# A change to a kernel

A Trainium2 kernel in raw Bass. Each change is traced through the code before it is run; then its result is given, and at the end why.

## The inputs

From the reference program:

~~~python
kernel_name = 'mk_gnn_preln_d4_gnn_r64_3d1b52'
~~~

The reference program's inputs, by name, type and shape:

~~~text
x: float32 [100000, 64]
src: int32 [50000]
dst: int32 [50000]
edge_attr_64: float32 [50000, 64]
L0_gnn_W3: float32 [128, 64]
L0_gnn_b3: float32 [128]
L0_gnn_W4: float32 [64, 128]
L0_gnn_b4: float32 [64]
L1_gnn_W: float32 [64, 64]
L1_gnn_b: float32 [64]
L1_gnn_eps: float32 []
L2_gnn_attn_w: float32 [1, 128]
L2_gnn_temp: float32 [9]
~~~

## The kernel

This version passes the check below. Parts that the changes do not touch are left out, as marked.

~~~python
_N, _E, _D = 100000, 50000, 64
def _build(nc, x, src, dst, edge_attr, W3, b3, W4, b4, W1, b1, eps, attn_w, temp, out):
    import math
    from contextlib import ExitStack
    import concourse.bass as bass
    from concourse import mybir
    f32, f16, i32 = mybir.dt.float32, mybir.dt.float16, mybir.dt.int32
    ALU = mybir.AluOpType
    ACT = mybir.ActivationFunctionType
    AXX = mybir.AxisListType.X
    ds = bass.ds
    P = 128
    N, E, D = _N, _E, _D
    HID = W3.shape[0]
    CH = 14
    NCH = 28
    COLS = CH * NCH
    EP = P * COLS
# ... lines 19 to 22 left out
    XC = COLS + 2
    AW = D + 3
    REG = EP + 1
# ... lines 26 to 37 left out
    K3 = 10
# ... lines 39 to 41 left out
    with ctx:
        def sb(name, shape, dt=f32):
            return ctx.enter_context(nc.sbuf_tensor(name, shape, dt))
        def sem(name):
            return ctx.enter_context(nc.semaphore(name))
# ... lines 47 to 52 left out
        tab_e = dram("tab_e", [N + REG, D])
        alt_d = dram("alt_d", [REG, AW])
        alt_e = dram("alt_e", [REG, D])
        raw = dram("raw", [EP, D])
        attr = dram("attr", [EP, D])
# ... lines 58 to 63 left out
        X = sb("X", [P, XC, D])
        colS = sb("colS", [P, COLS])
        mx = sb("mx", [P, COLS])
        dst_gat = sb("dst_gat", [P, COLS], i32)
        eidx = sb("eidx", [P, COLS], i32)
        dst_out = sb("dst_out", [P, COLS], i32)
# ... lines 70 to 73 left out
        cont = sb("cont", [P, COLS])
# ... lines 75 to 78 left out
        after = sb("after", [P, COLS])
        tend = sb("tend", [P, COLS])
        dinv = sb("dinv", [P, XC])
        dnorm = sb("dnorm", [P, XC])
        snE = sb("snE", [P, COLS])
# ... lines 84 to 86 left out
        tmpB = sb("tmpB", [P, COLS])
# ... lines 88 to 92 left out
        base = sb("base", [P, 1])
# ... lines 94 to 98 left out
        WI = sb("WI", [1, 16], i32)
        WB = sb("WB", [P, 16])
# ... lines 101 to 120 left out
        mixb = sb("mixb", [P, K3 + 1])
        wk = sb("wk", [P, 1])
        lneps = sb("lneps", [P, 1])
        zrow = sb("zrow", [1, AW])
        G = sb("G", [P, 2, CH, AW])
        idxs = sb("idxs", [P, 2, CH], i32)
# ... lines 127 to 131 left out
        SL = 2 * CH * D
        shared = sb("shared", [P, 2 * SL + 4 * P])
# ... lines 134 to 138 left out
        carry = sb("carry", [P, AW])
# ... lines 140 to 143 left out
        rowsA = sb("rowsA", [P, CH, D])
# ... lines 145 to 149 left out
        chn = sb("chn", [P, 4, CH])
# ... lines 151 to 156 left out
        tcar = sb("tcar", [P, AW])
        oidx = sb("oidx", [P, CH], i32)
        ok = sb("ok", [P, 1])
# ... lines 160 to 166 stand in the diff
        IT = sb("IT", [P, P])
        MF = sb("MF", [P, P + 1])
        mrep = sb("mrep", [P, AW])
        row = sb("row", [1, 2, P + 1])
        fm = sb("fm", [P, 8])
        flat = X[:, :, :].rearrange("p a b -> p (a b)")
# ... lines 173 to 175 left out
        dst0, next0, prev0, src0 = (early(k).bitcast(i32) for k in range(4))
        cont0, goes0, place0, after0, hm, tm, HT, clsadd, at0 = (early(k) for k in range(4, 13))
        placeI, end0, hi0, lo0 = (early(k).bitcast(i32) for k in range(13, 17))
# ... lines 179 to 196 left out
        edge_slot = [spare[:, :, :], G[:, 1, :, 0:D]]
        dead_rows = [shared[:, n * CH * D:(n + 1) * CH * D].rearrange("p (j f) -> p j f", f=D) for n in range(4)]
# ... lines 199 to 204 left out
        TR = ctx.enter_context(nc.psum_tensor("TR", [P, 1024], f32))
        HP = ctx.enter_context(nc.psum_tensor("HP", [P, 4, 512], f32))
        TR1 = ctx.enter_context(nc.psum_tensor("TR1", [P, 1024], f32))
# ... lines 208 to 215 left out
        dve_step = sem("dve_step")
        pool_step = sem("pool_step")
# ... lines 218 to 246 left out
        gathered3 = [sem("gathered3_0"), sem("gathered3_1")]
        used = [sem("used0"), sem("used1")]
        raw_ready = sem("raw_ready")
        raw_stored = [sem("raw_stored0"), sem("raw_stored1")]
# ... lines 251 to 253 left out
        edges_gathered = [sem("edges_gathered0"), sem("edges_gathered1")]
        edges_stored = [sem("edges_stored0"), sem("edges_stored1")]
# ... lines 256 to 280 left out
        step_done = sem("step_done")
        final_ready = sem("final_ready")
        final_stored = sem("final_stored")
        zeros_ready = sem("zeros_ready")
        zeros_stored = sem("zeros_stored")
        dead_gathered = sem("dead_gathered")
        early_ready = sem("early_ready")
        early_stored = sem("early_stored")
        class Reached:
            def __init__(self, eng, name, start=0):
                self.eng, self.reg = eng, eng.alloc_register(name)
                eng.reg_mov(self.reg, start)
            def more(self, n):
                self.eng.reg_add(self.reg, self.reg, n)
                return self.reg
            def skip(self, n):
                self.eng.reg_add(self.reg, self.reg, n)
        FIRST = 1
        sp_waited, pool_waited, pe_waited = sem("sp_waited"), sem("pool_waited"), sem("pe_waited")
        def cols(t, c, n=CH):
            return t[:, ds(c * n, n)]
        def seats(table, first, c):
            return table[first:first + EP, :].rearrange("(p j) f -> p j f", p=P)[:, ds(c * CH, CH), :]
        def nodes(table, first):
            return table[ds(first, TILE), :].rearrange("(p j) f -> p j f", p=P)
        def wide(t, n=D):
            return t.unsqueeze(2).to_broadcast([t.shape[0], t.shape[1], n])
        def flat_rows(t, R):
            return t.unsqueeze(1).to_broadcast([P, R, t.shape[1]])
        TILES = [t * TILE for t in range(NT - 1)] + [N - TILE]
        TR_OF = [TR, TR1]
# ... lines 312 to 318 stand in the diff
        DURING = [7, 3, 2, 1, 1]
        PAIRS = NT // 2 - 1
        block = ctx.enter_context(nc.Block())
        @block.sync
        def _(sp):
            r_used = [Reached(sp, f"sp_used{s}", FIRST) for s in (0, 1)]
# ... lines 325 to 331 left out
            for t, v in ((b4b, b4), (b1b, b1), (tempb, temp)):
                sp.dma_start(t[:, :], v.unsqueeze(0).to_broadcast([P, t.shape[1]])).then_inc(loaded, 16)
            sp.dma_start(eps1[:, :], eps.unsqueeze(0).to_broadcast([P, 1])).then_inc(loaded, 16)
            sp.dma_start(attn[:, :], attn_w.to_broadcast([P, 2 * D])).then_inc(loaded, 16)
# ... lines 336 to 350 left out
            def load_tiles(first, last):
                with sp.Fori(first, last) as i:
                    for s in (0, 1):
                        sp.wait_ge(x_free[s], r_xf[s].reg)
                        sp.sem_inc(sp_waited, 1)
# ... lines 356 to 365 left out
            for s in (0, 1):
                sp.wait_ge(x_free[s], r_xf[s].reg)
                sp.sem_inc(sp_waited, 1)
                r_xf[s].skip(1)
                sp.dma_start(xin[:, s, :, :], nodes(x, TILES[NT - 2 + s])).then_inc(x_loaded[s], 16)
            sp.wait_ge(widths_ready, 1)
            for n in range(5):
# ... lines 373 to 378 stand in the diff
                sp.wait_ge(out_stored[s], FIRST + 16 * NT // 2)
                sp.sem_inc(sp_waited, 1)
            sp.wait_ge(widest_ready, 1)
            sp.dma_start(widest, fr[0:5, 6:7]).then_inc(widest_stored, 16)
            sp.wait_ge(widest_stored, 16)
            sp.dma_start(WB[:, 2:7], widest.rearrange("a o -> o a").to_broadcast([P, 5])).then_inc(widest_loaded, 16)
            r_fs = Reached(sp, "sp_fs")
            r_st = {k: Reached(sp, f"sp_stored_{k}", FIRST) for k in "bc"}
            for k, t in (("a", tab_a), ("b", tab_b), ("c", tab_c)):
                if k == "c":
                    sp.wait_ge(attr_stored[0], 16 * MID)
                    sp.wait_ge(attr_stored[1], 16 * MID)
                    sp.wait_ge(edges_stored[0], 16 * EDGES)
                    sp.wait_ge(edges_stored[1], 16 * EDGES)
# ... lines 393 to 397 left out
                sp.sem_inc(sp_waited, 1)
                sp.wait_ge(f_stored, r_fs.more(16))
                sp.sem_inc(sp_waited, 1)
                with sp.Fori(0, NCH // 2) as i:
                    for s in (0, 1):
                        c = 2 * i + s
                        sp.wait_ge(used[s], r_used[s].reg)
                        sp.sem_inc(sp_waited, 1)
                        r_used[s].skip(1)
                        sp.dma_start(own[:, s, :, :], seats(t, N, c)).then_inc(own_loaded[s], 16)
                        if k == "c":
                            sp.dma_start(ea[:, s, :, :], seats(attr, 0, c)).then_inc(ea_loaded[s], 16)
        @block.gpsimd
        def _(pool):
            r_step = Reached(pool, "pool_steps")
            r_used = [Reached(pool, f"pool_used{s}", FIRST) for s in (0, 1)]
            r_raw = [Reached(pool, f"pool_raw{s}", FIRST) for s in (0, 1)]
            r_lk = [Reached(pool, f"pool_lk{s}") for s in (0, 1)]
# ... lines 416 to 423 left out
            pool.reg_mov(zero, 0)
            def last_row(table):
                pool.reg_add(bound, zero, table.shape[0] - 1)
# ... lines 427 to 432 left out
            pool.iota(placeI[:, :], pattern=[[1, COLS]], base=0, channel_multiplier=COLS).then_inc(pool_step, 1)
            pool.wait_ge(pool_step, r_step.more(1))
            pool.sem_inc(pool_waited, 1)
            pool.iota(p512[:, :], pattern=[[1, 1]], base=0, channel_multiplier=512).then_inc(pool_step, 1)
            pool.wait_ge(pool_step, r_step.more(1))
            pool.sem_inc(pool_waited, 1)
            pool.iota(iotaN, pattern=[[1, LOB]], base=0, channel_multiplier=LOB).then_inc(pool_step, 1)
            pool.wait_ge(pool_step, r_step.more(1))
            pool.sem_inc(pool_waited, 1)
            pool.iota(iota16[:, :], pattern=[[1, LOB]], base=0, channel_multiplier=0,
                      allow_small_or_imprecise_dtypes=True).then_inc(pool_step, 1)
            pool.wait_ge(pool_step, r_step.more(1))
            pool.sem_inc(pool_waited, 1)
            pool.memset(ident[:, :], 0.0).then_inc(pool_step, 1)
            pool.wait_ge(pool_step, r_step.more(1))
            pool.sem_inc(pool_waited, 1)
            pool.affine_select(out=ident[:, :], in_=ident[:, :], compare_op=ALU.not_equal, fill=1.0,
                               base=0, pattern=[[-1, P]], channel_multiplier=1).then_inc(pool_step, 1)
            pool.wait_ge(pool_step, r_step.more(1))
# ... lines 452 to 456 left out
            with pool.Fori(0, NCH // 2) as i:
                for s in (0, 1):
                    pool.tensor_copy(idxs[:, s, :], cols(end0, 2 * i + s))
                    pool.tensor_copy(vals[:, s, :], cols(place0, 2 * i + s)).then_inc(pool_step, 1)
                    pool.wait_ge(pool_step, r_step.more(1))
# ... lines 462 to 490 left out
            with pool.Fori(0, LEVELS + 1):
# ... lines 492 to 506 left out
                with pool.Fori(0, NCH // 2) as i:
                    with pool.If(i * (2 * CH) < short_cols):
# ... lines 509 to 515 left out
                        for s in (0, 1):
                            pool.wait_ge(looked[s], r_lk[s].more(16 * CH))
                            pool.sem_inc(pool_waited, 1)
                            pool.tensor_copy(cols(got, 2 * i + s), look[:, s, :]).then_inc(pool_step, 1)
                            pool.wait_ge(pool_step, r_step.more(1))
# ... lines 521 to 525 left out
            def attr_rows(c, first):
                pool.tensor_copy(idxs[:, 0, :], cols(eidx, c)).then_inc(pool_step, 1)
                pool.wait_ge(pool_step, r_step.more(1))
# ... lines 529 to 551 left out
            gather(X[:, FC, :], x, fidx[:, F_DST:F_DST + 1], x_gathered)
            with pool.Fori(HEAD, MID) as c:
                attr_rows(c, False)
            r_es2 = [Reached(pool, f"pool_edges{s}") for s in (0, 1)]
            def edge_rows(c, s, first=False):
                if not first:
                    pool.wait_ge(edges_stored[s], r_es2[s].more(16))
                    pool.sem_inc(pool_waited, 1)
                pool.tensor_copy(idxs[:, s, :], cols(eidx, c)).then_inc(pool_step, 1)
                pool.wait_ge(pool_step, r_step.more(1))
                pool.sem_inc(pool_waited, 1)
# ... lines 563 to 584 stand in the diff
                with pool.Fori(0, NCH // 2) as i:
                    for s in (0, 1):
                        pool.wait_ge(used[s], r_used[s].reg)
                        pool.sem_inc(pool_waited, 1)
                        r_used[s].skip(1)
                        pool.wait_ge(raw_stored[s], r_raw[s].reg)
                        pool.sem_inc(pool_waited, 1)
                        r_raw[s].skip(16)
                        pool.tensor_copy(idxs[:, s, :], cols(idx, 2 * i + s)).then_inc(pool_step, 1)
                        pool.wait_ge(pool_step, r_step.more(1))
                        pool.sem_inc(pool_waited, 1)
                        last_row(table)
                        for j in range(CH):
                            gather(G[:, s, j, 0:W], table, idxs[:, s, j:j + 1], gathered[s])
            def narrow_sweep(table, k, W, done, widths=WI):
                wide_to = pool.value_load(widths[0:1, ds(k, 1)], min_val=0, max_val=COLS)
                with pool.Fori(0, NCH // 2) as i:
                    with pool.If(i * (2 * CH) < wide_to):
                        for s in (0, 1):
                            pool.wait_ge(used[s], r_used[s].reg)
                            pool.sem_inc(pool_waited, 1)
                            r_used[s].skip(1)
                            pool.wait_ge(raw_stored[s], r_raw[s].reg)
                            pool.sem_inc(pool_waited, 1)
                            r_raw[s].skip(16)
                            pool.tensor_copy(idxs[:, s, :], cols(idxC, 2 * i + s)).then_inc(pool_step, 1)
                            pool.wait_ge(pool_step, r_step.more(1))
                            pool.sem_inc(pool_waited, 1)
                            if s == 0:
                                pool.wait_ge(f_stored, r_fs.reg)
# ... lines 615 to 618 left out
            def front_sums(table, at, last, W):
                for s in (0, 1):
                    pool.wait_ge(raw_stored[s], r_raw[s].reg)
# ... lines 622 to 625 left out
            def front_rows(table, col, frm, wait=True):
# ... lines 627 to 631 left out
                if wait:
                    pool.wait_ge(f_stored, r_fs.reg)
# ... lines 634 to 677 left out
            last_row(tab_e[0:N, :])
            for j in range(CH * K3):
                gather(dead_rows[j // CH][:, j % CH, :], tab_e[0:N, :], idxA[:, EARLY + j:EARLY + j + 1], dead_gathered)
                if j % (2 * CH) == 2 * CH - 1:
                    pool.wait_ge(dead_gathered, 16 * (j + 1))
# ... lines 683 to 685 left out
            front_rows(tab_e, F_TAB_W, rowsE[:, 0, :])
            pool.wait_ge(dense_stored["e"][0], FIRST + 16 * NT // 2)
            pool.wait_ge(dense_stored["e"][1], FIRST + 16 * NT // 2)
# ... lines 689 to 700 stand in the diff
                    pool.sem_inc(pool_waited, 1)
                last_row(out)
                for j in range(a, b):
                    scatter(out, oidx[:, j:j + 1], rowsA[:, j, :], early_stored)
            with pool.Fori(0, K3 // 2) as n:
# ... lines 706 to 713 stand in the diff
                    front_rows(to, put, FR[:, 0, 0:D], False)
                    pool.wait_ge(step_done, r_sd.more(1))
                    pool.sem_inc(pool_waited, 1)
            pool.wait_ge(final_ready, 1)
            last_row(out)
            static = range(EARLY)
            for j in static:
                scatter(out, dst_out[:, j:j + 1], X[:, j, :], final_stored)
            scatter(out, fidx[:, F_OUT:F_OUT + 1], X[:, FC, :], final_stored)
            with pool.Fori(1, K3 + 1) as k:
                again = pool.value_load(againI[0:1, ds(k, 1)], min_val=0, max_val=1)
                with pool.If(again > 0):
                    pool.tensor_copy(rowsA[:, :, :], X[:, ds(k * CH + (EARLY - CH), CH), :])
                    pool.tensor_copy(idxs[:, 0, :], dst_out[:, ds(k * CH + (EARLY - CH), CH)]).then_inc(pool_step, 1)
                    pool.wait_ge(pool_step, r_step.more(1))
                    pool.sem_inc(pool_waited, 1)
                    last_row(out)
                    for j in range(CH):
                        scatter(out, idxs[:, 0, j:j + 1], rowsA[:, j, :], early_stored)
                    pool.wait_ge(early_stored, r_es.more(16 * CH))
# ... lines 734 to 736 left out
        def _(act):
            r_var = Reached(act, "act_var")
            r_rows = Reached(act, "act_rows")
            r_raw = Reached(act, "act_raw")
# ... lines 741 to 768 left out
            def store_rows(to, frm, s):
                act.wait_ge(rows_ready, r_rows.more(1))
                act.dma_start(to, frm).then_inc(s, 16)
            def store_raw(to, s, W):
                act.wait_ge(raw_ready, r_raw.more(1))
                act.dma_start(to, G[:, s, :, 0:W]).then_inc(raw_stored[s], 16)
# ... lines 775 to 894 left out
            def step_d(table, first, k):
                wide_to = act.value_load(WI[0:1, ds(k, 1)], min_val=0, max_val=COLS)
                with act.Fori(0, NCH // 2) as i:
                    with act.If(i * (2 * CH) < wide_to):
                        for s in (0, 1):
                            exps()
                            store_raw(seats(table, first, 2 * i + s), s, AW)
# ... lines 902 to 904 left out
                nc.scalar.activation(fm[:, 6:8], fm[:, 4:6], ACT.Exp).then_inc(exp_ready, 1)
# ... lines 906 to 908 left out
            with act.Fori(0, NCH // 2) as i:
                for s in (0, 1):
                    root(CH)
# ... lines 912 to 918 stand in the diff
                            store_raw(seats(table, first, 2 * i + s), s, D)
            with act.Fori(0, K3 // 2) as n:
                step_e(alt_e, 0, 2 * n + 1)
                step_e(tab_e, N, 2 * n + 2)
        @block.tensor
        def _(pe):
# ... lines 925 to 930 left out
            def turn(rows, R, T=TR):
# ... lines 932 to 956 left out
            def linear(rows, R, T=TR, w=w1T):
                turn(rows, R, T)
                for r in range(R):
                    h = r % 2
                    at = h * 512 + r // 2 * D
# ... lines 962 to 1050 left out
        def _(dve):
# ... lines 1052 to 1059 left out
            r_gat3 = [Reached(dve, f"dve_gat3_{s}") for s in (0, 1)]
# ... lines 1061 to 1069 left out
            def nth():
                steps[0] += 1
                return steps[0]
            def fresh():
                dve.sem_clear(dve_step)
                steps[0] = 0
# ... lines 1076 to 1622 left out
            def begin():
                v.memset(carry[:, :], 0.0).then_inc(dve_step, 1)
                dve.wait_ge(dve_step, nth())
            def sums(s, W, go):
                for j in range(CH):
                    before = carry[:, 0:W] if j == 0 else G[:, s, j - 1, 0:W]
# ... lines 1629 to 1633 left out
            def chain(s, W, go):
                for j in range(CH):
                    before = carry[:, 0:W] if j == 0 else G[:, s, j - 1, 0:W]
# ... lines 1637 to 1654 left out
            def stage_b(m, o, dv, R, ready, s=None):
# ... lines 1656 to 1662 left out
                dve.wait_ge(stored["b"], r_stored["b"].reg)
# ... lines 1664 to 1666 left out
                v.tensor_tensor(rowsB[:, 0:R, :], TR[:, 0:R * D].rearrange("p (a b) -> p a b", b=D),
                                wide(dv), ALU.mult).then_inc(dve_step, 1)
# ... lines 1669 to 1671 left out
            def sums_a(c, s):
                v.tensor_copy(chn[:, 2 * s, :], cols(cont, c))
                v.tensor_copy(chn[:, 2 * s + 1, :], dinv[:, ds(c * CH, CH)]).then_inc(dve_step, 1)
# ... lines 1675 to 1681 left out
                v.tensor_tensor(mixed[s][:, :, :], mixed[s][:, :, :], wide(chn[:, 2 * s + 1, :]), ALU.mult).then_inc(dve_step, 1)
                dve.wait_ge(dve_step, nth())
                dve.sem_inc(mixed_ready, 1)
            def rows_of_b(s):
                dve.wait_ge(stored["b"], r_stored["b"].reg)
                r_stored["b"].skip(16)
                dve.wait_ge(conv_ready, r_conv.more(1))
                v.tensor_tensor(rowsB[:, :, :], TR_OF[s][:, 0:CH * D].rearrange("p (a b) -> p a b", b=D),
                                wide(chn[:, 2 * s + 1, :]), ALU.mult).then_inc(dve_step, 1)
# ... lines 1691 to 1706 left out
            dve.wait_ge(dve_step, nth())
            dve.wait_ge(widest_loaded, 16)
            v.tensor_copy(WB[:, 7:16], WB[:, 6:7].to_broadcast([P, 9])).then_inc(dve_step, 1)
            dve.wait_ge(dve_step, nth())
            v.memset(again[:, 0:1], float(COLS))
# ... lines 1712 to 1728 stand in the diff
            v.tensor_scalar(WP[:, 1:2], full[0:1, 0:1], float(COLS - EARLY), float(EARLY), ALU.mult, ALU.add)
            v.tensor_copy(againI[:, :], again[0:1, :]).then_inc(dve_step, 1)
            dve.wait_ge(dve_step, nth())
            v.tensor_scalar(again[:, :], again[:, :], float(BIG), None, ALU.mult).then_inc(dve_step, 1)
            dve.wait_ge(dve_step, nth())
            dve.wait_ge(f_stored, r_fs.more(16))
            def stage_c(m, o, dv, xr, R, ready, s=None):
                v.tensor_tensor(agg[:, 0:R, :], m, o, ALU.add).then_inc(dve_step, 1)
                dve.wait_ge(dve_step, nth())
                if s is not None:
                    dve.sem_inc(used[s], 1)
                v.tensor_tensor(agg[:, 0:R, :], agg[:, 0:R, :], wide(dv), ALU.mult).then_inc(dve_step, 1)
                dve.wait_ge(dve_step, nth())
                v.tensor_tensor(agg[:, 0:R, :], agg[:, 0:R, :], flat_rows(b4b[:, :], R), ALU.add).then_inc(dve_step, 1)
# ... lines 1743 to 1745 left out
                dve.wait_ge(stored["c"], r_stored["c"].reg)
# ... lines 1747 to 1751 left out
            with dve.Fori(0, NCH // 2) as i:
                fresh()
                for s in (0, 1):
                    c = 2 * i + s
                    v.tensor_copy(chn[:, 0, :], cols(cont, c))
                    v.tensor_copy(chn[:, 1, :], dinv[:, ds(c * CH, CH)]).then_inc(dve_step, 1)
# ... lines 1758 to 1769 left out
            def sums_c(c, s):
                g = G[:, s, :, 0:D]
                v.tensor_copy(chn[:, s, :], cols(cont, c)).then_inc(dve_step, 1)
# ... lines 1773 to 1807 left out
            v.tensor_copy(fm[:, 2:3], rowsD[:, 0, D + 1:D + 2]).then_inc(dve_step, 1)
            dve.wait_ge(dve_step, nth())
            def spread():
                v.copy_predicated(s2V[:, :], front[:, :].bitcast(i32),
                                  fm[:, 2:3].to_broadcast([P, COLS])).then_inc(dve_step, 1)
# ... lines 1813 to 1817 left out
                v.tensor_copy(fm[:, 0:1], s2E[:, 0:1]).then_inc(dve_step, 1)
# ... lines 1819 to 1827 left out
                v.tensor_copy(fm[:, 1:2], MI[:, 128:129]).then_inc(dve_step, 1)
                dve.wait_ge(dve_step, nth())
                v.scalar_tensor_tensor(s2E[:, :], after[:, :], fm[:, 1:2], s2E[:, :], ALU.mult, ALU.add).then_inc(dve_step, 1)
# ... lines 1831 to 1839 left out
            spread()
            dve.wait_ge(f_stored, r_fs.more(16))
            v.tensor_copy(idxC[:, :], idxA[:, :]).then_inc(dve_step, 1)
# ... lines 1843 to 1849 stand in the diff
                dve.wait_ge(dve_step, nth())
                v.memset(ms[:, 0:1], NEG).then_inc(dve_step, 1)
                dve.wait_ge(dve_step, nth())
                begin()
                def attention_chunk(c, s):
                    g = G[:, s, :, :]
                    r1, s1, e0, e1, a, p, rd, rw = (sm[:, n, :] for n in range(8))
                    v.tensor_copy(chn[:, 0, :], cols(cont, c))
                    v.tensor_copy(chn[:, 1, :], cols(s2E, c))
                    v.tensor_copy(chn[:, 2, :], cols(pen, c)).then_inc(dve_step, 1)
                    dve.wait_ge(dve_step, nth())
                    dve.wait_ge(gathered[s], r_gat[s].more(16 * CH))
                    if first:
# ... lines 1863 to 1871 left out
                    v.tensor_tensor(e0, s1, chn[:, 1, :], ALU.add).then_inc(dve_step, 1)
# ... lines 1873 to 1894 left out
                    v.tensor_tensor(g, g, wide(p, AW), ALU.mult).then_inc(dve_step, 1)
# ... lines 1896 to 1900 left out
                    v.tensor_scalar(rw, rd, wk[:, 0:1], None, ALU.mult).then_inc(dve_step, 1)
                    dve.wait_ge(dve_step, nth())
                    v.tensor_tensor(agg[:, :, :], g[:, :, 0:D], wide(rw), ALU.mult).then_inc(dve_step, 1)
# ... lines 1904 to 1907 left out
                if first:
                    with dve.Fori(0, NCH // 2) as i:
                        fresh()
                        for s in (0, 1):
                            attention_chunk(2 * i + s, s)
                else:
                    wide_to = dve.value_load(WI[0:1, ds(k, 1)], min_val=0, max_val=COLS)
                    dve.reg_mov(at_pair, 0)
                    with dve.Fori(0, NCH // 2) as i:
                        with dve.If(i * (2 * CH) + wide_to > COLS - 2 * CH):
                            fresh()
# ... lines 1919 to 1925 stand in the diff
                v.tensor_scalar(IT[0:AW, :], allcT[0:AW, :], -NEG, NEG, ALU.mult, ALU.add).then_inc(dve_step, 1)
                dve.wait_ge(dve_step, nth())
                at_one(fm[:, 3:4], tend, mx[:, :])
                v.tensor_copy(mrep[:, :], fm[:, 3:4].to_broadcast([P, AW])).then_inc(dve_step, 1)
# ... lines 1930 to 1948 left out
                v.tensor_copy(fm[:, 1:2], MI[:, 256:257]).then_inc(dve_step, 1)
# ... lines 1950 to 1952 left out
                v.tensor_tensor(fm[:, 3:4], fm[:, 0:1], fm[:, 1:2], ALU.max).then_inc(dve_step, 1)
                dve.wait_ge(dve_step, nth())
                v.tensor_scalar(fm[:, 4:6], fm[:, 0:2], fm[:, 3:4], None, ALU.subtract).then_inc(dve_step, 1)
# ... lines 1956 to 1971 left out
                v.tensor_scalar(FR[:, 0, :], FR[:, 0, :], fm[:, 6:7], None, ALU.mult).then_inc(dve_step, 1)
# ... lines 1973 to 1978 left out
                v.reciprocal(fm[:, 4:5], FR[:, 0, D + 2:D + 3]).then_inc(dve_step, 1)
                dve.wait_ge(dve_step, nth())
                v.tensor_tensor(fm[:, 2:3], fm[:, 4:5], FR[:, 0, D + 1:D + 2], ALU.mult).then_inc(dve_step, 1)
                dve.wait_ge(dve_step, nth())
                v.tensor_tensor(fm[:, 4:5], fm[:, 4:5], wk[:, :], ALU.mult).then_inc(dve_step, 1)
# ... lines 1984 to 1993 left out
            with dve.Fori(2, K2 + 1) as k:
                fresh()
                step_d(k)
            with dve.Fori(0, NCH // 2) as i:
                fresh()
                for s in (0, 1):
                    dve.wait_ge(seats_stored["e"][s], r_seats["e"][s].reg)
                    r_seats["e"][s].skip(16)
                    stage_e(row_be[s][:, :, :], xcols(2 * i + s), CH, rows_ready)
            dve.wait_ge(seats_stored["e"][1], r_seats["e"][1].reg)
            v.tensor_copy(idxC[:, :], idxA[:, :]).then_inc(dve_step, 1)
            dve.wait_ge(dve_step, nth())
            stage_e(rowsE[:, 0:2, :], X[:, FC:XC, :], 2, f_ready)
# ... lines 2007 to 2036 stand in the diff
                dve.wait_ge(dve_step, nth())
                dve.sem_inc(raw_ready, 1)
# ... lines 2039 to 2078 stand in the diff
                dve.wait_ge(dve_step, nth())
                dve.sem_inc(f_ready, 1)
                next_seats()
# ... lines 2082 to 2091 stand in the diff
_ARGS = ["x", "src", "dst", "edge_attr_64", "L0_gnn_W3", "L0_gnn_b3", "L0_gnn_W4", "L0_gnn_b4",
         "L1_gnn_W", "L1_gnn_b", "L1_gnn_eps", "L2_gnn_attn_w", "L2_gnn_temp"]
def kernel(**inputs):
# ... lines 2095 to 2110 left out
~~~

## The check

Each version is built for the chip and then run in the instruction-level simulator with its race detector on. The run must end, and the outputs must be finite and agree with the reference within bounds. A version can fail by a data race, a semaphore race, a deadlock, NaN or inf, wrong values, a read of memory that it has not written, or a refusal by the build. The simulator fills memory that was never written with NaN and refuses most reads of bytes that still belong to an earlier tile.

## Change 1, to the kernel above

~~~diff
--- before.py
+++ after.py
@@ -160,7 +160,7 @@
         again = sb("again", [P, 16])
         againI = sb("againI", [1, 16], i32)
         WP = sb("WP", [1, 16], i32)
-        past = sb("past", [1, 3, 16], i32)
+        turns = sb("turns", [1, 2, 16], i32)
         full = sb("full", [P, 2])
         fown = sb("fown", [P, 2, D])
         TF = sb("TF", [P, P + 1])
@@ -312,7 +312,7 @@
         SPLIT = NCH - K3
         EARLY = CH * SPLIT
         assert SPLIT % 2 == 0 and len(dead_rows) == K3
-        HEAD, MID = 5, 6
+        HEAD, MID = 5, 8
         EDGES = (NCH - MID) // 2
         assert MID + 2 * EDGES == NCH
         LEAD, LEVELS = 1, 4
@@ -373,6 +373,14 @@
                 sp.dma_start(widths[n], wc[:, n:n + 1]).then_inc(widths_stored, 16)
             sp.wait_ge(widths_stored, 80)
             sp.dma_start(IT[0:5, 0:P], widths.rearrange("c p o -> c (p o)")).then_inc(widths_loaded, 16)
+            r_eg = [Reached(sp, f"sp_edges{s}") for s in (0, 1)]
+            def store_edges(c, s):
+                sp.wait_ge(edges_gathered[s], r_eg[s].more(16 * CH))
+                sp.sem_inc(sp_waited, 1)
+                sp.dma_start(seats(attr, 0, c), edge_slot[s]).then_inc(edges_stored[s], 16)
+            with sp.Fori(0, EDGES) as i:
+                store_edges(2 * i + MID, 0)
+                store_edges(2 * i + (MID + 1), 1)
             for s in (0, 1):
                 sp.wait_ge(x_free[s], r_xf[s].reg)
                 sp.sem_inc(sp_waited, 1)
@@ -563,22 +571,13 @@
                 last_row(edge_attr)
                 for j in range(CH):
                     gather(edge_slot[s][:, j, :], edge_attr, idxs[:, s, j:j + 1], edges_gathered[s])
-            r_eg = [Reached(pool, f"pool_eg{s}") for s in (0, 1)]
-            def store_edges(c, s):
-                pool.wait_ge(edges_gathered[s], r_eg[s].more(16 * CH))
-                pool.sem_inc(pool_waited, 1)
-                pool.dma_start(seats(attr, 0, c), edge_slot[s]).then_inc(edges_stored[s], 16)
             edge_rows(MID, 0, True)
             for h in (0, 1):
                 pool.wait_ge(attr_stored[h], 16 * MID)
             edge_rows(MID + 1, 1, True)
-            store_edges(MID, 0)
             with pool.Fori(1, EDGES) as i:
                 edge_rows(2 * i + MID, 0)
-                store_edges(2 * i + (MID - 1), 1)
                 edge_rows(2 * i + (MID + 1), 1)
-                store_edges(2 * i + MID, 0)
-            store_edges(NCH - 1, 1)
             for s in (0, 1):
                 pool.wait_ge(edges_stored[s], 16 * EDGES)
             def sweep(table, idx, W):
@@ -689,12 +688,6 @@
             pool.sem_inc(pool_waited, 1)
             r_er = Reached(pool, "pool_er")
             r_es = Reached(pool, "pool_es", 16 * CH * K3)
-            def past_dead(k):
-                for s in (0, 1):
-                    chunks = pool.value_load(past[0:1, 0, ds(k, 1)], min_val=0, max_val=NCH)
-                    pool.reg_add(r_used[s].reg, r_used[s].reg, chunks)
-                    stores = pool.value_load(past[0:1, 1, ds(k, 1)], min_val=0, max_val=16 * NCH)
-                    pool.reg_add(r_raw[s].reg, r_raw[s].reg, stores)
             def early_rows(a, b):
                 if a == 0:
                     pool.wait_ge(early_ready, r_er.more(1))
@@ -706,8 +699,6 @@
                 for table, to, k, at, last, put in ((tab_e, alt_e, 2 * n + 1, F_SEAT, F_TSEAT, F_SEAT_W),
                                                     (alt_e, tab_e, 2 * n + 2, F_TAB, F_TTAB, F_TAB_W)):
                     narrow_sweep(table, k, D, gathered3, WP)
-                    if table is tab_e:
-                        past_dead(k)
                     early_rows(0, CH - 4)
                     front_sums(to, at, last, D)
                     early_rows(CH - 4, CH)
@@ -912,7 +903,7 @@
                     store_rows(seats(tab_e, N, 2 * i + s), row_be[s][:, :, :], seats_stored["e"][s])
             root(2)
             def step_e(table, first, k):
-                wide_to = act.value_load(WI[0:1, ds(k, 1)], min_val=0, max_val=COLS)
+                wide_to = act.value_load(WP[0:1, ds(k, 1)], min_val=0, max_val=COLS)
                 with act.Fori(0, NCH // 2) as i:
                     with act.If(i * (2 * CH) < wide_to):
                         for s in (0, 1):
@@ -1712,17 +1703,15 @@
             for k in range(1, K3 + 1):
                 v.memset(again[:, k:k + 1], float(EARLY + (k - 1) * CH))
             v.memset(again[:, K3 + 1:16], float(COLS))
-            v.memset(past[:, :, :], 0)
+            v.memset(turns[:, :, :], 0)
             v.tensor_scalar(full[:, 0:1], WB[:, 2:3], float(EARLY), None, ALU.is_gt)
             v.tensor_scalar(full[:, 1:2], WB[:, 2:3], float(EARLY), None, ALU.is_le)
             v.tensor_copy(WI[:, :], WB[0:1, :]).then_inc(dve_step, 1)
             dve.wait_ge(dve_step, nth())
             v.tensor_copy(WP[:, :], WI[:, :])
-            v.tensor_scalar(past[:, 0, 1:2], full[0:1, 1:2], float(K3 // 2), None, ALU.mult)
-            v.tensor_scalar(past[:, 1, 1:2], full[0:1, 1:2], float(16 * K3 // 2), None, ALU.mult)
-            for i in range(SPLIT // 2, NCH // 2):
-                v.tensor_scalar(past[:, 2, i:i + 1], full[0:1, 0:1], float(16 * CH * (i + 1 - SPLIT // 2)),
-                                float(16 * CH * SPLIT // 2), ALU.mult, ALU.add)
+            v.tensor_copy(turns[:, 0, 2:16], WB[0:1, 2:16])
+            v.tensor_scalar(turns[:, 0, 1:2], full[0:1, 0:1], float(COLS - EARLY), None, ALU.mult)
+            v.memset(turns[:, 1, 1:2], SPLIT // 2)
             v.tensor_tensor(again[:, 2:16], WB[:, 2:16], again[:, 2:16], ALU.is_gt)
             v.tensor_tensor(again[:, 1:2], WB[:, 2:3], again[:, 1:2], ALU.is_gt).then_inc(dve_step, 1)
             dve.wait_ge(dve_step, nth())
@@ -1843,7 +1832,6 @@
             dve.wait_ge(dve_step, nth())
             dve.sem_inc(step_done, 1)
             at_pair = dve.alloc_register("dve_pair")
-            r_out = [Reached(dve, f"dve_out{s}", FIRST + 16 * 4 * (NCH // 2)) for s in (0, 1)]
             def step_d(k, first=False):
                 v.tensor_copy(wcol[:, :], WB[:, ds(k, 1)])
                 v.tensor_copy(wk[:, :], tempb[:, ds(k, 1)]).then_inc(dve_step, 1)
@@ -1919,7 +1907,6 @@
                             pair_now = dve.snap(at_pair, min_val=0, max_val=NCH // 2 - 1)
                             for s in (0, 1):
                                 attention_chunk(pair_now * 2 + s, s)
-                                r_out[s].skip(16)
                             dve.reg_add(at_pair, at_pair, 1)
                 fresh()
                 v.memset(MF[0:AW, 0:1], NEG)
@@ -2007,30 +1994,19 @@
             dve.wait_ge(f_stored, r_fs.more(16))
             begin()
             r_es = Reached(dve, "dve_es")
-            few = TR[:, 0:CH * D].bitcast(i32).rearrange("p (j f) -> p j f", f=D)
             def early_copy(k):
                 v.tensor_scalar(oidx[:, :], dst_out[:, ds(k * CH + (EARLY - CH), CH)], ok[:, 0:1], None, ALU.add)
                 v.tensor_copy(rowsA[:, :, :], X[:, ds(k * CH + (EARLY - CH), CH), :]).then_inc(dve_step, 1)
                 dve.wait_ge(dve_step, nth())
                 dve.sem_inc(early_ready, 1)
-            def last_chunk(c, s, rows=None):
+            def last_chunk(c, s):
                 g = G[:, s, :, 0:D]
-                if rows is not None:
-                    come = dve.value_load(past[0:1, 2, c // 2:c // 2 + 1], min_val=1, max_val=16 * COLS)
-                    dve.wait_ge(raw_stored[s], r_out[s].reg)
-                    r_out[s].skip(16)
-                    dve.wait_ge(gathered3[s], come)
                 v.tensor_copy(chn[:, 0, :], cols(cont, c))
                 v.tensor_copy(chn[:, 2, :], dnorm[:, ds(c * CH, CH)])
                 v.tensor_copy(chn[:, 1, :], cols(snE, c)).then_inc(dve_step, 1)
                 dve.wait_ge(dve_step, nth())
-                if rows is None:
-                    dve.wait_ge(gathered3[s], r_gat3[s].more(16 * CH))
-                    v.tensor_tensor(g, g, wide(chn[:, 1, :]), ALU.mult).then_inc(dve_step, 1)
-                else:
-                    v.copy_predicated(g, few, rows).then_inc(dve_step, 1)
-                    dve.wait_ge(dve_step, nth())
-                    v.tensor_tensor(g, g, wide(chn[:, 1, :]), ALU.mult).then_inc(dve_step, 1)
+                dve.wait_ge(gathered3[s], r_gat3[s].more(16 * CH))
+                v.tensor_tensor(g, g, wide(chn[:, 1, :]), ALU.mult).then_inc(dve_step, 1)
                 dve.wait_ge(dve_step, nth())
                 sums(s, D, chn[:, 0, :])
                 v.tensor_tensor(g, g, wide(chn[:, 2, :]), ALU.mult).then_inc(dve_step, 1)
@@ -2039,40 +2015,67 @@
                 v.scalar_tensor_tensor(xcols(c), g, wk[:, 0:1], xcols(c), ALU.mult, ALU.add).then_inc(dve_step, 1)
                 dve.wait_ge(dve_step, nth())
                 dve.sem_inc(used[s], 1)
-            def step_e(k, first=False):
+            late_sn, late_go, late_sum = mx, tmpB, mrep
+            def dead_chunk(n):
+                r = dead_rows[n]
+                at = EARLY + n * CH
+                v.tensor_tensor(r, r, wide(late_sn[:, at:at + CH]), ALU.mult).then_inc(dve_step, 1)
+                dve.wait_ge(dve_step, nth())
+                for j in range(CH):
+                    before = late_sum[:, 0:D] if j == 0 else r[:, j - 1, :]
+                    v.scalar_tensor_tensor(r[:, j, :], before, cont[:, at + j:at + j + 1], r[:, j, :],
+                                           ALU.mult, ALU.add).then_inc(dve_step, 1)
+                    dve.wait_ge(dve_step, nth())
+                v.tensor_copy(late_sum[:, 0:D], r[:, CH - 1, :]).then_inc(dve_step, 1)
+                dve.wait_ge(dve_step, nth())
+                v.tensor_tensor(r, r, wide(dnorm[:, at:at + CH]), ALU.mult).then_inc(dve_step, 1)
+                dve.wait_ge(dve_step, nth())
+                v.scalar_tensor_tensor(X[:, at:at + CH, :], r, wk[:, 0:1], X[:, at:at + CH, :], ALU.mult, ALU.add).then_inc(dve_step, 1)
+                dve.wait_ge(dve_step, nth())
+            def carried(n, m):
+                at, to = EARLY + n * CH, EARLY + (n + m) * CH
+                r = shared[:, 0:m * CH * D].rearrange("p (j f) -> p j f", f=D)
+                v.tensor_tensor(r, flat_rows(late_sum[:, 0:D], m * CH), wide(late_go[:, at:to]), ALU.mult).then_inc(dve_step, 1)
+                dve.wait_ge(dve_step, nth())
+                v.tensor_tensor(X[:, at:to, :], X[:, at:to, :], r, ALU.add).then_inc(dve_step, 1)
+                dve.wait_ge(dve_step, nth())
+            def head():
+                v.tensor_copy(wk[:, :], mixb[:, 1:2])
+                v.tensor_scalar(late_sn[:, EARLY:COLS], snE[:, EARLY:COLS], full[:, 1:2], None, ALU.mult)
+                v.tensor_tensor_scan(late_go[:, EARLY:COLS], cont[:, EARLY:COLS], cont[:, EARLY:COLS], 1.0,
+                                     ALU.mult, ALU.mult)
+                v.memset(late_sum[:, :], 0.0)
+                v.memset(carry[:, :], 0.0).then_inc(dve_step, 1)
+                dve.wait_ge(dve_step, nth())
+                dve.wait_ge(dead_gathered, 16 * CH * K3)
+                dead_chunk(0)
+                for i in range(SPLIT // 2):
+                    fresh()
+                    last_chunk(2 * i, 0)
+                    dead_chunk(i + 1)
+                    last_chunk(2 * i + 1, 1)
+                v.tensor_tensor(late_go[:, EARLY:COLS], late_go[:, EARLY:COLS], dnorm[:, EARLY:COLS], ALU.mult)
+                v.tensor_copy(late_sum[:, 0:D], carry[:, 0:D])
+                v.tensor_tensor(fm[:, 0:1], wk[:, 0:1], full[:, 1:2], ALU.mult).then_inc(dve_step, 1)
+                dve.wait_ge(dve_step, nth())
+                v.tensor_scalar(late_go[:, EARLY:COLS], late_go[:, EARLY:COLS], fm[:, 0:1], None, ALU.mult).then_inc(dve_step, 1)
+                dve.wait_ge(dve_step, nth())
+                carried(0, 1)
+            def step_e(k):
                 v.tensor_copy(wcol[:, :], WB[:, ds(k, 1)])
                 v.tensor_copy(ok[:, :], again[:, ds(k, 1)])
                 v.tensor_copy(wk[:, :], mixb[:, ds(k, 1)]).then_inc(dve_step, 1)
                 dve.wait_ge(dve_step, nth())
-                if not first:
-                    early_copy(k)
-                begin()
-                if first:
-                    v.tensor_copy(TR[:, 0:CH * D], full[:, 1:2].to_broadcast([P, CH * D])).then_inc(dve_step, 1)
-                    dve.wait_ge(dve_step, nth())
-                    with dve.Fori(0, SPLIT // 2) as i:
+                early_copy(k)
+                todo = dve.value_load(turns[0:1, 0, ds(k, 1)], min_val=0, max_val=COLS)
+                dve.reg_mov(at_pair, dve.value_load(turns[0:1, 1, ds(k, 1)], min_val=0, max_val=NCH // 2 - 1))
+                with dve.Fori(0, NCH // 2) as i:
+                    with dve.If(i * (2 * CH) + todo > COLS - 2 * CH):
                         fresh()
+                        pair_now = dve.snap(at_pair, min_val=0, max_val=NCH // 2 - 1)
                         for s in (0, 1):
-                            last_chunk(2 * i + s, s)
-                            r_out[s].skip(16)
-                    dve.wait_ge(dead_gathered, 16 * CH * K3)
-                    for n in range(K3):
-                        last_chunk(SPLIT + n, n % 2, dead_rows[n])
-                        if n == 0:
-                            early_copy(k)
-                    for s in (0, 1):
-                        dve.reg_mov(r_gat3[s].reg,
-                                    dve.value_load(past[0:1, 2, NCH // 2 - 1:NCH // 2], min_val=1, max_val=16 * COLS))
-                else:
-                    wide_to = dve.value_load(WI[0:1, ds(k, 1)], min_val=0, max_val=COLS)
-                    dve.reg_mov(at_pair, 0)
-                    with dve.Fori(0, NCH // 2) as i:
-                        with dve.If(i * (2 * CH) + wide_to > COLS - 2 * CH):
-                            fresh()
-                            pair_now = dve.snap(at_pair, min_val=0, max_val=NCH // 2 - 1)
-                            for s in (0, 1):
-                                last_chunk(pair_now * 2 + s, s)
-                            dve.reg_add(at_pair, at_pair, 1)
+                            last_chunk(pair_now * 2 + s, s)
+                        dve.reg_add(at_pair, at_pair, 1)
                 fresh()
                 carry_in(D)
                 v.tensor_scalar(FR[:, 0, 0:D], FR[:, 0, 0:D], dnorm[:, FC:FC + 1], None, ALU.mult).then_inc(dve_step, 1)
@@ -2082,10 +2085,13 @@
                 v.scalar_tensor_tensor(X[:, FC, :], FR[:, 0, 0:D], wk[:, 0:1], X[:, FC, :], ALU.mult, ALU.add).then_inc(dve_step, 1)
                 dve.wait_ge(dve_step, nth())
                 dve.wait_ge(early_stored, r_es.more(16 * CH))
+                for n in (1, 4, 7):
+                    carried(n, 3)
+                v.memset(late_sum[:, :], 0.0)
+                begin()
                 dve.wait_ge(f_stored, r_fs.more(16))
-            step_e(1, True)
-            begin()
-            with dve.Fori(2, K3 + 1) as k:
+            head()
+            with dve.Fori(1, K3 + 1) as k:
                 fresh()
                 step_e(k)
             dve.sem_inc(final_ready, 1)
~~~

### Trace

1. Hunks in order.
 - `past` [1,3,16] i32 becomes `turns` [1,2,16] i32: 64 bytes per partition fewer.
 - `MID` goes from 6 to 8, so `EDGES` goes from 11 to 10.
 - `store_edges` moves from the Pool queue to SP (`attr`, `edge_slot`, `edges_gathered`, `edges_stored`).
 - Pool loses `past_dead`.
 - ScalarE `step_e` reads `WP` in place of `WI`.
 - VectorE fills `turns`; `r_out`, `few` and the `rows` path of `last_chunk` go.
 - `dead_chunk`, `carried` and `head` arrive, with `late_sn, late_go, late_sum = mx, tmpB, mrep`, the `dead_rows` views and `shared`.
 - `step_e` runs for k = 1..10, driven by `turns`.

2. `MID`: 8 + 2*10 = 28 = `NCH`, so the assert holds. `Fori(HEAD, MID)` gives chunks 5, 6 and 7. Both attr waits use `16 * MID` symbolically. The storing loop for `attr_stored` is left out.

3. Could the edge stores on SP deadlock or race?
 - Pool gathers chunk 8 into slot 0 and chunk 9 into slot 1, each adding 16*14 = 224 to `edges_gathered[s]`.
 - SP waits 224 on slot 0, stores chunk 8, waits 224 on slot 1, stores chunk 9.
 - For i = 1 Pool waits `edges_stored[0]` ≥ 16 before refilling slot 0. The next gathers cannot raise `edges_gathered[0]` before SP has passed 224, so each wait has one meaning.
 - The last trip i = 9 has chunks 26 and 27, totals 2240, and `edges_stored` = 160 = 16*`EDGES`.
 - The last two x tiles are issued by SP before this loop. What follows it is `x_free`, `out_stored` and the widest load. No printed wait of the edge gathers needs those, so it closes.

4. `turns`. `v.memset(turns[:, :, :], 0)` precedes the wait after `WI`. Columns 2..15 then take `WB`, column 1 takes `full * 140`, and `turns[0,1,1]` = 9. The `again` instruction behind them increments `dve_step`, which is awaited before any `value_load`. The operands are one partition in SBUF with fp32 to int32 conversion, as the `WI` copy does. Every word is written.

5. Trip counts with `EARLY` = 14*18 = 252 and `COLS` = 392.
 - Not full (`WB[2]` ≤ 252): `WP[1]` = 252. Pool `i*28 < 252` gives i = 0..8, which is 18 chunks. `head` runs `last_chunk` 18 times. In `step_e(1)`, todo = 0 and 28*i > 364 is never true (13*28 = 364), so there are no further chunks. ScalarE with `WP` also stores 18.
 - Full: `WP[1]` = 392 and Pool has 28 chunks. `head` takes 18, then 140 + 28*i > 364 holds for i = 9..13, pairs 9 to 13 from `at_pair` = 9, so 10 more. ScalarE stores 28.
 - For k ≥ 2, todo = `WB[k]` from pair 0, with the same count on all three engines.
 - `used`, `raw_ready`, `raw_stored` and `gathered3` agree, so removing `past_dead` and `r_out` leaves no counter mismatch.

6. Does ScalarE read `WP` after its writing? Its preceding stores wait `rows_ready`, raised by `stage_e`, which follows VectorE's `WP` write and wait. Closed.

7. `dead_chunk`: n = 0, then 1..9, ten views for `K3` = 10. `dead_gathered` is awaited at 16*140 first. When full, gathers bounded by `last_row(tab_e[0:N])` may leave bytes untouched; the lines giving those views prior content are partly left out. `late_sn` is zero there, and 0 times NaN would remain NaN, but the views were shared working buffers. No conclusion rests on it.

8. `carried`: `late_go` is the running product of `cont` from column 252, times `dnorm`, `wk` and the few flag. `carried(0,1)` handles columns 252..265 before `early_copy(1)` copies them. The trips n = 1, 4, 7 with m = 3 cover 266..391. `shared[:, 0:2688]` overlays `dead_rows[0..2]`, consumed by then. For k ≥ 2 `late_sum` is zero. Whether `carry_in` uses `tmpB` or `mrep` is left out.

9. Who now writes the step-1 sums of columns 252..391 into `alt_e` when the case is not full?
 - Before the change, each of the ten dead chunks went through `last_chunk`, which copied rows into `G`, summed, scaled and raised `raw_ready`. ScalarE's `step_e` used `WI[1]`. The old `past_dead` added `K3 // 2` to `r_used` and 16*`K3 // 2` to `r_raw` per slot, which shows all 28 chunks were stored.
 - After it, `dead_chunk` works inside `dead_rows` and ends at `X[:, at:at + CH, :]`. It never raises `raw_ready`, and ScalarE stops at chunk 17. `store_raw` reads only `G`. No changed line stores the dead sums.

10. Are those seats read?
 - `dead_rows` are gathered under the bound `tab_e[0:N]`, so in this case the dead columns have sources in the node part of the table, while the seats of destinations stand at N and above.
 - `again[:, 1:2]` compares `WB[2]` with 252. A dead column therefore takes a contribution in step 1 but none in step 2. That describes a destination whose sources all lack incoming edges.
 - Its own step-1 value is nonzero. If that destination is the source of another edge, step 2 needs its value. With x→s→t, s sits in a dead column and t's edge must read s's seat from `alt_e`.
 - With 100000 nodes and 50000 edges such chains are plentiful if the edges are random: about half the edges belong to dead-only segments, and about 0.39 of nodes have an incoming edge.

11. Could `next_seats` mask such seats to the zero row? Its body is left out. The width it may use, `wcol`, is still `WB[:, ds(k, 1)]`, and column 1 was the full width, as the old 28-chunk store count shows. The step-1 mask has not been narrowed to 252, and masking would drop a real second-hop term anyway.

12. Is the not-full case the likely one? Under the random estimate live columns average near 196 of 392, with a maximum over 128 partitions near 225, under 252. So `full` is 0 and the missing stores matter.

13. What does step 2 read? `narrow_sweep` of `alt_e` gathers rows of chunks 18..27 that no printed line has written. The DRAM scratch holds NaN there. `last_chunk` multiplies by `snE`, sums along `cont`, and adds into X, which goes to `out`.

14. Weighing: the counters match and the SP move closes. The first certain-looking fault is the absent store of the dead seats into `alt_e`, met in step 2 as unwritten NaN data. The hidden uses of `tmpB` and `mrep` rank below. The forecast is failure with NaN; the remaining doubt is the unseen column order and `next_seats`.

Verdict before the run: it produces NaN or inf (chance of passing: 27 in 100).

### Result

The version produced NaN or inf.

~~~text
NonfiniteError: alt_e has 448 nan elements, 5.46875% of the runs that the gather moves
~~~

## Trying a fix

Step 9 found it: `dead_chunk` never stores its sums in `alt_e`. The message's 448 elements are 7 unwritten rows of `D` = 64, and 7 of `P` = 128 runs is 5.46875%. The rows need the carry past column 251 added, then storing before `front_sums`.

~~~diff
--- before.py
+++ after.py
@@ -287,4 +287,6 @@
         early_ready = sem("early_ready")
         early_stored = sem("early_stored")
+        late_ready = sem("late_ready")
+        late_stored = sem("late_stored")
         class Reached:
             def __init__(self, eng, name, start=0):
@@ -416,4 +418,7 @@
                         if k == "c":
                             sp.dma_start(ea[:, s, :, :], seats(attr, 0, c)).then_inc(ea_loaded[s], 16)
+            sp.wait_ge(late_ready, 1)
+            for n in range(K3):
+                sp.dma_start(seats(alt_e, 0, SPLIT + n), dead_rows[n]).then_inc(late_stored, 16)
         @block.gpsimd
         def _(pool):
@@ -701,4 +706,5 @@
                     narrow_sweep(table, k, D, gathered3, WP)
                     early_rows(0, CH - 4)
+                    pool.wait_ge(late_stored, 16 * K3)
                     front_sums(to, at, last, D)
                     early_rows(CH - 4, CH)
@@ -2056,9 +2062,19 @@
                     last_chunk(2 * i + 1, 1)
                 v.tensor_tensor(late_go[:, EARLY:COLS], late_go[:, EARLY:COLS], dnorm[:, EARLY:COLS], ALU.mult)
-                v.tensor_copy(late_sum[:, 0:D], carry[:, 0:D])
-                v.tensor_tensor(fm[:, 0:1], wk[:, 0:1], full[:, 1:2], ALU.mult).then_inc(dve_step, 1)
-                dve.wait_ge(dve_step, nth())
-                v.tensor_scalar(late_go[:, EARLY:COLS], late_go[:, EARLY:COLS], fm[:, 0:1], None, ALU.mult).then_inc(dve_step, 1)
-                dve.wait_ge(dve_step, nth())
+                v.tensor_copy(late_sum[:, 0:D], carry[:, 0:D]).then_inc(dve_step, 1)
+                dve.wait_ge(dve_step, nth())
+                v.tensor_scalar(late_go[:, EARLY:COLS], late_go[:, EARLY:COLS], full[:, 1:2], None, ALU.mult).then_inc(dve_step, 1)
+                dve.wait_ge(dve_step, nth())
+                for n in range(K3):
+                    r = dead_rows[n]
+                    at = EARLY + n * CH
+                    v.tensor_tensor(rowsA[:, :, :], flat_rows(late_sum[:, 0:D], CH), wide(late_go[:, at:at + CH]), ALU.mult).then_inc(dve_step, 1)
+                    dve.wait_ge(dve_step, nth())
+                    v.tensor_tensor(r, r, rowsA[:, :, :], ALU.add).then_inc(dve_step, 1)
+                    dve.wait_ge(dve_step, nth())
+                dve.sem_inc(late_ready, 1)
+                v.tensor_scalar(late_go[:, EARLY:COLS], late_go[:, EARLY:COLS], wk[:, 0:1], None, ALU.mult).then_inc(dve_step, 1)
+                dve.wait_ge(dve_step, nth())
+                dve.wait_ge(late_stored, 16 * K3)
                 carried(0, 1)
             def step_e(k):
~~~

Ten stores fill chunks 18 to 27 of `alt_e` with complete scaled sums, and both VectorE and Pool wait for 160. `carried` then may reuse `shared`. When `full` is set, the later raw stores overwrite these rows in order. SP has no further work, so no cycle appears. The risks are two more semaphores, the free state of `rowsA`, and a use of `tmpB` or `mrep` in the left-out `carry_in` that the NaN hid. Chance of passing: 76 in 100.

The patched version passed the check.

The pass confirms that completed rows of chunks 18 to 27, stored before `front_sums`, remove the NaN: a cure. It was not run on a chip. The free state of `rowsA` and `carry_in` were judged without their lines. The run does not show which gather failed, and it likely took only the not-full path, so the overwrite when `full` is set stays unproven. VectorE now waits in `head` for all ten stores.

## Why change 1 failed

The rule is the check's own: the simulator fills memory that was never written with NaN, so each seat that a gather reads needs a store ordered before that gather. Before the change, `last_chunk` took every dead chunk through `G` and raised `raw_ready`, while `WI` let ScalarE store all 28 chunks. In the printed call order the first reader of `alt_e` is `front_sums(to, at, last, D)` of step 1, but the unstored rows are first read by step 2's `narrow_sweep` of `alt_e`. On a chip (not run) the gather would return whatever DRAM held; the code shows harm.

The trace in hindsight. Step 9 decided it: `dead_chunk` raises no `raw_ready` and ScalarE stops at chunk 17. Step 14's "met in step 2" holds, though Pool calls `front_sums` on `alt_e` in step 1, before step 2's sweep, and the patched version places Pool's wait there.

The result shows that at least one gather does reach unstored seats. It also bears out step 12's guess of the not-full case, since with `full` set all 28 chunks are stored. Steps 7, 8 and 11 leaned on left-out lines (`dead_rows` content, `carry_in`, `next_seats`), and steps 10 and 12 on assumed random edges.

What the trace did not draw from step 8 is that the dead rows lack the carry past column 251: `carried` adds it to `X` alone, so storing the rows as `dead_chunk` leaves them would have put incomplete sums in `alt_e` for a segment that crosses that column.

To carry over. When work on some chunks moves to a new routine, list every output of the old one, here both the `X` update and the `raw_ready` store to `alt_e`, and check that someone still writes each, with its full value, before its next reader. Matching semaphore counts do not show this, because producer and storer can shrink together.
